# A change to a kernel

A Trainium2 kernel in raw Bass. Each change is traced through the code before it is run; then its result is given, and at the end why.

## The inputs

From the reference program:

~~~python
kernel_name = 'mk_adaln_ffn_d2_seqx_r4_bd91c2'
~~~

The reference program's inputs, by name, type and shape:

~~~text
x: float32 [128, 64, 1024]
cond_128: float32 [128, 128]
fside_S_0: float32 [64]
L0_cond_W0: float32 [128, 128]
L0_cond_b0: float32 [128]
L0_cond_W1: float32 [128, 128]
L0_cond_b1: float32 [128]
L0_cond_W2: float32 [128, 8]
L0_cond_b2: float32 [8]
L0_cond_weight: float32 [8, 64, 64, 1]
L0_cond_bias_k: float32 [8, 64]
L0_ffn_W_base: float32 [1024, 1024]
L0_ffn_b_base: float32 [1024]
L0_ffn_W_gate: float32 [8, 1024]
L0_ffn_W_thr: float32 [1, 1024]
L0_ffn_b_thr: float32 [1]
L0_ffn_A: float32 [8, 16, 1024]
L0_ffn_B: float32 [8, 1024, 16]
L1_cond_weight: float32 [64, 16, 9]
L1_cond_c_weight: float32 [64, 128]
L1_ffn_gate_w: float32 [8, 1024]
L1_ffn_base_w: float32 [1024, 1024]
L1_ffn_base_b: float32 [1024]
L1_ffn_lora_A: float32 [8, 16, 1024]
L1_ffn_lora_B: float32 [8, 1024, 16]
~~~

## The kernel

This version passes the check below. Parts that the changes do not touch are left out, as marked.

~~~python
import concourse.bass as bass
from concourse import mybir
from contextlib import ExitStack
F32 = mybir.dt.float32
F32R = mybir.dt.float32r
U32 = mybir.dt.uint32
ALU = mybir.AluOpType
ACT = mybir.ActivationFunctionType
AX = mybir.AxisListType
P = 128
C = 64
H = 1024
KT = H // P
HB = 512
# ... lines 15 to 17 left out
G, GC = 4, 16
TAPS, REACH = 9, 4
BR = 8
Q = H // BR
EIGHTHS = ((0, 3), (3, 6), (6, 8))
BANK0 = tuple(a * H // BR for a, _ in EIGHTHS)
UP_EIGHTHS = (0, 1, 2, 6, 3, 4, 5, 7)
BANKN = tuple((b - a) * H // BR for a, b in EIGHTHS)
NW = H + NAG[0]
BG = P // GC
SHIFT_ROWS = ((0, 112), (112, P - 1))
SHIFTS = 16 * len(SHIFT_ROWS)
STORE0 = 16 * (1 + BG)
# ... lines 31 to 37 stand in the diff
CH = H // NC
def bcast(ap, axis, n):
    v = ap.unsqueeze(axis)
    shape = list(v.shape)
    shape[axis] = n
    return v.broadcast_to(shape)
def build(nc, x, condw, condr, mixw, l0w, l0b, l0B, convw, l1w, l1b, l1B, out):
    NT = x.shape[0]
    STEPS = NT // P
    STORED0 = STORE0 * (STEPS // 2)
    x1 = nc.dram_tensor("x1_scratch", [NT, H], F32).ap()
    x1b = nc.dram_tensor("x1_block_scratch", [NT, H], F32).ap()
    rows = nc.dram_tensor("row_scratch", [2, STEPS, P], F32).ap()
    atts = nc.dram_tensor("att_scratch", [2, STEPS, MODES], F32).ap()
    with ExitStack() as ctx:
        def sb(name, shape, dt=F32):
            return ctx.enter_context(nc.sbuf_tensor(name, shape, dt))
        def sem(name):
            return ctx.enter_context(nc.semaphore(name))
        stage = sb("stage", [P, KT, NW])
        Whi, Wlo = sb("Whi", [P, KT, NW], F32R), sb("Wlo", [P, KT, NW], F32R)
        Bhi, Blo = sb("Bhi", [P, 2, H], F32R), sb("Blo", [P, 2, H], F32R)
        CT = sb("CT", [P, G, 2, 2, P], F32R)
        shifted = sb("shifted", [P, 2, HB])
        bias = sb("bias", [P, H])
        Xraw = sb("Xraw", [P, 2, H])
        Xhi, Xlo = sb("Xhi", [P, H], F32R), sb("Xlo", [P, H], F32R)
        Y = sb("Y", [P, H])
        Yhi, Ylo = sb("Yhi", [P, 2, H], F32R), sb("Ylo", [P, 2, H], F32R)
        res = sb("res", [P, 2, H])
        outb = sb("outb", [P, 2, H])
        row = sb("row", [P, 2, P])
        attb = sb("attb", [P, STEPS, MODES])
        mixbuf = sb("mixbuf", [P, 2, MODES * C])
        mixT, prod = (mixbuf[:, i, :].rearrange("p (k o) -> p k o", k=MODES) for i in range(2))
        side = mixbuf[:, :, :]
        agg = sb("agg", [P, C])
        M = sb("M", [P, 2, P], F32R)
# ... lines 76 to 78 left out
        ident = sb("ident", [P, P])
        iota = sb("iota", [P, E_])
        small = sb("small", [P, 64])
        idx = sb("idx", [P, E_], U32)
        nmax, den, rec = small[:, 0:1], small[:, 2:4], small[:, 4:6]
        texp, wsum, guard, rguard = small[:, 6:7], small[:, 7:8], small[:, 8:9], small[:, 9:10]
        nbthr, m8 = small[:, 10:11], small[:, 16:24]
        eg, adapted, wrelu, wts = small[:, 24:32], small[:, 32:40], small[:, 40:48], small[:, 48:56]
        diff, idxf, e2, s2, r2 = small[:, 1:2], small[:, 56:58], small[:, 58:59], small[:, 59:60], small[:, 60:61]
        hot2, hot12 = small[:, 24:32], small[:, 32:40]
# ... lines 89 to 94 stand in the diff
        conds = outb[:, 1, 0:condw.shape[1]]
# ... lines 96 to 108 stand in the diff
        craw = flat[:, H:H + G * 2 * P].rearrange("p (g w n) -> p g w n", g=G, w=2)
        b0raw = outb[:, 0, :]
        cond_in, condr_in, mix_in = sem("cond_in"), sem("condr_in"), sem("mix_in")
        b0_in, bias_in = sem("b0_in"), sem("bias_in")
        w_in = [sem(f"w_in{k}") for k in range(KT)]
# ... lines 114 to 119 stand in the diff
        base_tile = sem("base_tile")
        x_loaded = [sem(f"x_loaded{p}") for p in range(2)]
        g_loaded = [sem(f"g_loaded{p}") for p in range(2)]
        r_loaded = [sem(f"r_loaded{p}") for p in range(2)]
        row_loaded = [sem(f"row_loaded{p}") for p in range(2)]
        stored = [sem(f"stored{p}") for p in range(2)]
        side_zero, side_out, side_in, y_sum = sem("side_zero"), sem("side_out"), [sem(f"side_in{h}") for h in range(2)], sem("y_sum")
        x_hi, x_lo = sem("x_hi"), sem("x_lo")
        prod_ready, agg_ready, m_hi, m_lo = sem("prod_ready"), sem("agg_ready"), sem("m_hi"), sem("m_lo")
        mixed, y_part, y_chunk, yhi_half, ylo_half = sem("mixed"), sem("y_part"), sem("y_chunk"), sem("yhi_half"), sem("ylo_half")
        base_done, ag_copied = sem("base_done"), sem("ag_copied")
        nmax_ready, exp_ready, gate0 = sem("nmax_ready"), sem("exp_ready"), sem("gate0")
        m8_ready, diff_ready, exp2_ready, gate1 = sem("m8_ready"), sem("diff_ready"), sem("exp2_ready"), sem("gate1")
        hw_ready, tr_done, ht_hi, ht_lo = sem("hw_ready"), sem("tr_done"), sem("ht_hi"), sem("ht_lo")
        wts_ready, up_done = sem("wts_ready"), sem("up_done")
        res_ready, rest_added, o_done = sem("res_ready"), sem("rest_added"), sem("o_done")
        def as_f32(ap):
            return ap.bitcast(F32)
# ... lines 138 to 157 left out
        def _(sp):
            def load_x(j, par, layer):
                n = 2 * j + par
                if layer == 0:
                    sp.dma_start(Xraw[:, par, 0:H], x[bass.ds(n * P, P), :]).then_inc(x_loaded[par], 16)
                else:
                    sp.dma_start(Xraw[:, par, :], x1b[bass.ds((n - STEPS) * P, P), :]).then_inc(g_loaded[par], 16)
                sp.dma_start(row[:, par, :], rows[layer, bass.ds(n - layer * STEPS, 1), :].rearrange("a t -> (a t)")
                             .partition_broadcast(P)).then_inc(row_loaded[par], 16)
            sp.dma_start(conds, condw).then_inc(cond_in, 16)
            sp.dma_start(Xraw[:, 0, 0:H], x[0:P, :]).then_inc(x_loaded[0], 16)
# ... lines 169 to 192 stand in the diff
                n = 2 * j + par
                if lay2 is not None:
                    sp.wait_ge(x_hi, n + 1)
                    sp.wait_ge(x_lo, n + 1)
                    if lay == 0:
                        sp.wait_ge(res_ready, n + 1)
                    sp.wait_ge(y_chunk, NC * n + NC)
                    if lay2 == 1:
                        sp.wait_ge(stored[par], STORE0 * (j - STEPS // 2 + 2))
# ... lines 202 to 209 stand in the diff
                        to = craw[r * GC:(r + 1) * GC, :, :, :].rearrange("p g w (t o) -> p g w t o", o=GC)
                        t0, t1 = max(0, r - REACH), min(BR, r + REACH + 1)
                        u0 = t0 + REACH - r
                        sp.dma_start(to[:, :, 0, t0:t1, :], convw[:, :, u0:u0 + t1 - t0, :]).then_inc(conv_in, 16)
                        if r < REACH:
                            t0, t1, u0 = r + REACH, BR, 0
                        else:
                            t0, t1, u0 = 0, r - REACH + 1, BR + REACH - r
                        sp.dma_start(to[:, :, 1, t0:t1, :], convw[:, :, u0:u0 + t1 - t0, :]).then_inc(conv_in, 16)
                if isinstance(j, int) and n == STEPS - 1:
                    sp.dma_start(bias[:, :], l1b.partition_broadcast(P)).then_inc(bias_in, 16)
# ... lines 221 to 225 left out
                if isinstance(j, int) and n in (1, STEPS - 2):
                    if n > 1:
                        sp.wait_ge(s_hi, 3)
                        sp.wait_ge(s_loP, 2)
                    for k in range(0, KT // 2) if n == 1 else range(KT // 2, KT):
                        sp.dma_start(stage[:, k, 0:H + NAG[1]], l1w.rearrange("(p k) n -> p k n", p=P)[:, k, :])\
                            .then_inc(w_in[k], 16)
                if lay1 == 1:
                    sp.dma_start(res[:, 1 - par, :], x1[bass.ds((n + 1 - STEPS) * P, P), :])\
                        .then_inc(r_loaded[1 - par], 16)
            def shift(j, par, h):
                m = 2 * j + par - STEPS
                sp.wait_ge(side_out, NC * m + NC)
                if isinstance(m, int) and m == 0:
# ... lines 240 to 244 left out
            def store(j, par, layer):
# ... lines 246 to 248 left out
                sp.dma_start(to[bass.ds((n - layer * STEPS) * P, P), :], outb[:, par, :]).then_inc(stored[par], 16)
                if layer == 0:
                    blocks = x1b[bass.ds(n * P, P), :].rearrange("(r i) (b q) -> b i r q", r=BR, b=BG)
                    for b in range(BG):
                        sp.dma_start(blocks[b], outb[b * GC:(b + 1) * GC, par, :].rearrange("p (r q) -> p r q", r=BR))\
                            .then_inc(stored[par], 16)
            run(sp, step)
            store(STEPS - 1, 1, 1)
            for par in range(2):
# ... lines 258 to 263 stand in the diff
                               pattern=[[-1, P]], channel_multiplier=1).then_inc(consts, 1)
            for e in range(E_):
# ... lines 266 to 271 stand in the diff
                pool.wait_ge(w_hi, KT * layer + k + 1)
                w = H + NAG[layer]
                for i in range(PIECES):
                    piece = slice(i * w // PIECES, (i + 1) * w // PIECES)
                    last = pool.tensor_tensor(Wlo[:, k, piece], stage[:, k, piece], as_f32(Whi[:, k, piece]),
                                              ALU.subtract)
                last.then_inc(w_loP, 1)
            def low_x(j, par, layer):
                n = 2 * j + par
                w = H // PIECES
                pool.wait_ge(x_hi, n + 1)
                for i in range(PIECES):
                    piece = slice(i * w, (i + 1) * w)
# ... lines 285 to 294 stand in the diff
                n = 2 * j + par
                if layer == 0:
                    pool.wait_ge(x_loaded[par], 16 * (j + 1))
                    if not (isinstance(j, int) and j == 0):
                        pool.wait_ge(o_done, n - 1)
                    for i in range(PIECES):
                        r = slice(i * BR // PIECES, (i + 1) * BR // PIECES)
                        last = pool.tensor_tensor(res[:, par, :].rearrange("p (r q) -> p r q", r=BR)[:, r, :],
                                                  Xraw[:, par, 0:H].rearrange("p (q r) -> p r q", r=BR)[:, r, :],
                                                  bias[:, :].rearrange("p (r q) -> p r q", r=BR)[:, r, :], ALU.add)
                    last.then_inc(res_ready, 1)
                else:
                    if isinstance(j, int) and n == STEPS:
                        pool.wait_ge(bias_in, 32)
                    pool.wait_ge(r_loaded[par], 16 * (j - STEPS // 2 + 1))
                    for i in range(PIECES):
                        piece = slice(i * H // PIECES, (i + 1) * H // PIECES)
                        last = pool.tensor_tensor(res[:, par, piece], res[:, par, piece], bias[:, piece], ALU.add)
                    last.then_inc(res_ready, 1)
            residual(0, 0, 0)
            def step(j, par, lay0, lay, lay1, lay2):
# ... lines 316 to 323 stand in the diff
                        split_lo(k, 1)
                if lay2 is not None:
                    low_x(j + 1, par, lay2)
                if isinstance(j, int) and n == STEPS - 1:
                    for k in range(KT // 2 + 1, KT, 2):
                        split_lo(k, 1)
                if lay1 is not None:
                    residual(*after(j, par), lay1)
                if isinstance(j, int) and n == 1:
                    pool.wait_ge(s_hi, 2)
                    pool.tensor_tensor(Blo[:, 1, :], b1raw, as_f32(Bhi[:, 1, :]), ALU.subtract).then_inc(s_loP, 1)
                    pool.wait_ge(s_hi, 3)
                    pool.tensor_tensor(CT[:, :, 1, :, :], craw, as_f32(CT[:, :, 0, :, :]), ALU.subtract)\
                        .then_inc(s_loP, 1)
# ... lines 338 to 344 stand in the diff
                n = 2 * j + par
                if layer == 0:
                    act.wait_ge(x_loaded[par], 16 * (j + 1))
                else:
                    act.wait_ge(g_loaded[par], 16 * (j - STEPS // 2 + 1))
                if not (isinstance(n, int) and n == 0):
                    act.wait_ge(mixed, NC * n)
                nc.scalar.copy(Xhi[:, :], Xraw[:, par, :]).then_inc(x_hi, 1)
            def high_m(n):
                act.wait_ge(agg_ready, n + 1)
                nc.scalar.copy(M[0:C, 0, 0:C], agg[0:C, :])
                nc.scalar.copy(M[C:P, 0, C:P], agg[C:P, :]).then_inc(m_hi, 1)
            def split_y(j, par, layer, halves):
                n = 2 * j + par
                if 0 in halves and not (isinstance(j, int) and j == 0):
                    act.wait_ge(base_done, n - 1)
                for h in halves:
                    if layer == 0:
                        act.wait_ge(y_chunk, NC * n + 2 * h + 2)
                    else:
                        act.wait_ge(y_sum, 2 * (n - STEPS) + h + 1)
                    nc.scalar.copy(Yhi[:, par, h * HB:(h + 1) * HB], Y[:, h * HB:(h + 1) * HB])\
                        .then_inc(yhi_half, 1)
            def copy_side(j, par, chunks):
                m = 2 * j + par - STEPS
                for c in chunks:
                    act.wait_ge(y_chunk, NC * (m + STEPS) + c + 1)
                    if c == 0:
                        if isinstance(m, int) and m == 0:
                            act.wait_ge(agg_ready, STEPS)
# ... lines 375 to 379 left out
            def split_w(k, layer):
                act.wait_ge(w_in[k], 16 * (layer + 1))
                if layer:
                    if k < KT - 1:
                        act.wait_ge(base_tile, k + 1)
                    else:
# ... lines 386 to 396 stand in the diff
                                     accum_out=sum2[:, a:a + 1]).then_inc(act_cond, 1)
            act.wait_ge(consts, 3)
# ... lines 399 to 410 stand in the diff
            def step(j, par, lay0, lay, lay1, lay2):
                n = 2 * j + par
                last_of_0 = isinstance(j, int) and n == STEPS - 1
                if lay0 is not None:
                    weigh(*before(j, par), lay0)
                if lay1 == 0:
                    split_y(*after(j, par), 0, range(0, 1))
                    if lay2 is not None:
                        high_x(j + 1, par, lay2)
                    if lay0 is not None:
                        high_ht(*before(j, par))
                    split_y(*after(j, par), 0, range(1, 2))
                    if lay2 == 0:
                        high_m(n + 2)
                elif last_of_0:
                    split_w(0, 1)
                    split_w(1, 1)
                    copy_side(*after(j, par), range(0, 2))
                    split_w(2, 1)
                    copy_side(*after(j, par), range(2, NC))
                    split_w(3, 1)
                    high_ht(*before(j, par))
                    high_x(j + 1, par, lay2)
                    split_w(4, 1)
                    split_y(*after(j, par), 1, range(0, 1))
                    split_w(5, 1)
                    split_w(6, 1)
                    split_y(*after(j, par), 1, range(1, 2))
                    split_w(7, 1)
                elif lay1 == 1:
                    copy_side(*after(j, par), range(NC))
                    high_ht(*before(j, par))
                    if lay2 is not None:
                        high_x(j + 1, par, lay2)
                    split_y(*after(j, par), 1, range(2))
                else:
                    high_ht(*before(j, par))
                if isinstance(j, int) and n == 1:
                    act.wait_ge(l1s_in, 16)
                    nc.scalar.copy(Bhi[:, 1, :], b1raw).then_inc(s_hi, 1)
                    act.wait_ge(conv_in, 16 * 2 * BR)
                    nc.scalar.copy(CT[:, :, 0, :, :], craw).then_inc(s_hi, 1)
# ... lines 453 to 470 left out
        def _(dve):
            def mixing_matrix(n):
                nc.vector.tensor_tensor(prod, mixT, bcast(attv(n), 2, C), ALU.mult)\
                    .then_inc(prod_ready, 1)
                dve.wait_ge(prod_ready, n + 1)
                if not (isinstance(n, int) and n == 0):
                    dve.wait_ge(m_hi, n)
                nc.vector.tensor_reduce(agg[:, :], prod.rearrange("p k o -> p o k"), AX.X, ALU.add)\
                    .then_inc(agg_ready, 1)
            def low_m(n):
                dve.wait_ge(agg_ready, n + 1)
                dve.wait_ge(m_hi, n + 1)
                nc.vector.tensor_tensor(M[0:C, 1, 0:C], agg[0:C, :], as_f32(M[0:C, 0, 0:C]), ALU.subtract)
                nc.vector.tensor_tensor(M[C:P, 1, C:P], agg[C:P, :], as_f32(M[C:P, 0, C:P]), ALU.subtract)\
                    .then_inc(m_lo, 1)
            def attv(n):
                if isinstance(n, int):
                    return attb[:, n, :]
# ... lines 489 to 496 stand in the diff
                    if not (isinstance(n, int) and n == 0):
                        dve.wait_ge(yhi_half, 2 * n + (h - 1 if layer == 0 else 0))
                    if layer == 0:
                        bank = psT[:, c % 2, :].rearrange("p (b s n) -> p b s n", b=2, s=2)
                        y = Y[:, c * CH:(c + 1) * CH].rearrange("p (b n) -> p b n", b=2)
                        nc.vector.tensor_tensor(y, bank[:, :, 0, :], bcast(row[:, par, :], 1, 2), ALU.add).then_inc(y_part, 1)
                        dve.wait_ge(y_part, NC * n + c + 1)
                        nc.vector.tensor_tensor(y, bank[:, :, 1, :], y, ALU.add).then_inc(y_chunk, 1)
                    else:
                        bank = psT[:, c % 2, :].rearrange("p (b s t o) -> p b s t o", b=2, s=2, t=BR)
                        y = Y[:, :].rearrange("p (t b o) -> p b t o", t=BR, b=BG)[:, 2 * c:2 * c + 2]
                        add = bcast(row[:, par, c * 2 * GC:(c + 1) * 2 * GC].rearrange("p (b o) -> p b o", b=2), 2, BR)
                        nc.vector.tensor_tensor(y, bank[:, :, 0], add, ALU.add).then_inc(y_chunk, 1)
            def add_shifted(j, par, h):
                m = 2 * j + par - STEPS
                dve.wait_ge(side_in[h], SHIFTS * (m + 1))
                dve.wait_ge(y_chunk, NC * (m + STEPS) + NC)
                y = Y[:, h * HB:(h + 1) * HB]
                nc.vector.tensor_tensor(y, shifted[:, h, :], y, ALU.add).then_inc(y_sum, 1)
            def split_y(j, par, layer, halves):
                n = 2 * j + par
                for h in halves:
                    dve.wait_ge(yhi_half, 2 * n + h + 1)
                    nc.vector.tensor_tensor(Ylo[:, par, h * HB:(h + 1) * HB], Y[:, h * HB:(h + 1) * HB],
                                            as_f32(Yhi[:, par, h * HB:(h + 1) * HB]), ALU.subtract)\
                        .then_inc(ylo_half, 1)
            def split_w(k, layer):
                dve.wait_ge(w_hi, KT * layer + k + 1)
                w = H + NAG[layer]
                nc.vector.tensor_tensor(Wlo[:, k, 0:w], stage[:, k, 0:w], as_f32(Whi[:, k, 0:w]), ALU.subtract)\
                    .then_inc(w_lo, 1)
            def add_rest(j, par):
                n = 2 * j + par
                r0, r1 = EIGHTHS[2]
                rest = res[:, par, r0 * Q:r1 * Q]
                dve.wait_ge(res_ready, n + 1)
                nc.vector.tensor_tensor(rest, psB[:, 3 * par + 2, 0:BANKN[2]], rest, ALU.add).then_inc(rest_added, 1)
            def emit(j, par, layer):
# ... lines 535 to 537 left out
                if not (isinstance(j, int) and j == 0):
                    dve.wait_ge(stored[par], STORE0 * j if layer == 0 else STORED0 + 16 * (j - STEPS // 2))
                to = outb[:, par, :].rearrange("p (r q) -> p r q" if layer == 0 else "p (q r) -> p r q", r=BR)
                for b, (r0, r1) in enumerate(EIGHTHS):
                    if b < 2:
                        product = psB[:, 3 * par + b, 0:BANKN[b]].rearrange("p (r q) -> p r q", q=Q)
                    else:
                        product = psB[:, 3 * par:3 * par + 2, BANKN[0]:HB]
                    last = nc.vector.tensor_tensor(
                        to[:, r0:r1, :], product,
                        res[:, par, :].rearrange("p (r q) -> p r q", r=BR)[:, r0:r1, :], ALU.add)
                last.then_inc(o_done, 1)
            dve.wait_ge(condr_in, 16)
            dve.wait_ge(mm_cond, 4)
            nc.vector.tensor_tensor(lg, psG[0:STEPS, 128:144].rearrange("p (a k) -> p a k", a=2),
# ... lines 553 to 588 stand in the diff
                nc.vector.tensor_reduce(nmax, logits, AX.X, ALU.max, negate=True).then_inc(nmax_ready, 1)
                dve.wait_ge(exp_ready, n + 1)
                nc.vector.tensor_scalar(den[:, 1:2], texp, 1.0, 8.0, ALU.add, ALU.mult).then_inc(gate0, 1)
                dve.wait_ge(gate0, g + 1)
                nc.vector.reciprocal(rec, den).then_inc(gate0, 1)
                dve.wait_ge(gate0, g + 2)
                nc.vector.tensor_scalar(adapted, eg, rec[:, 0:1], rec[:, 1:2], ALU.mult, ALU.subtract)\
                    .then_inc(gate0, 1)
                dve.wait_ge(gate0, g + 3)
                nc.vector.tensor_scalar(wrelu, adapted, 0.0, 0.0, ALU.max, ALU.add, accum_out=wsum).then_inc(gate0, 1)
                dve.wait_ge(gate0, g + 4)
                nc.vector.scalar_tensor_tensor(guard, wsum, 0.0, wsum, ALU.is_equal, ALU.add).then_inc(gate0, 1)
                dve.wait_ge(gate0, g + 5)
                nc.vector.reciprocal(rguard, guard).then_inc(gate0, 1)
                dve.wait_ge(gate0, g + 6)
                return nc.vector.tensor_scalar(wts, wrelu, rguard, 2.0, ALU.mult, ALU.mult)
            def gates1(j, par, logits):
# ... lines 606 to 609 left out
                nc.vector.tensor_tensor(diff, m8[:, 1:2], m8[:, 0:1], ALU.subtract).then_inc(diff_ready, 1)
# ... lines 611 to 614 left out
                nc.vector.tensor_scalar(s2, e2, 1.0, None, ALU.add).then_inc(gate1, 1)
                dve.wait_ge(gate1, g + 3)
                nc.vector.reciprocal(r2, s2).then_inc(gate1, 1)
                nc.vector.tensor_scalar(hot2, iota[:, :], idxf[:, 1:2], e2, ALU.is_equal, ALU.mult).then_inc(gate1, 1)
                dve.wait_ge(gate1, g + 5)
                nc.vector.scalar_tensor_tensor(hot12, iota[:, :], idxf[:, 0:1], hot2, ALU.is_equal, ALU.add)\
                    .then_inc(gate1, 1)
                dve.wait_ge(gate1, g + 6)
                return nc.vector.tensor_scalar(wts, hot12, r2, 2.0, ALU.mult, ALU.mult)
            def weigh(j, par, layer):
                n = 2 * j + par
                w = NAG[layer]
                bank = psB[:, 3 * par + 2, BANKN[2]:BANKN[2] + w]
# ... lines 628 to 632 left out
                if not (isinstance(n, int) and n == 0):
                    dve.wait_ge(tr_done, n)
                nc.vector.tensor_tensor(hw[:, :].rearrange("p (e r) -> p e r", e=E_),
                                        ag[:, 0:ER].rearrange("p (e r) -> p e r", e=E_),
                                        bcast(wts, 2, R_), ALU.mult).then_inc(hw_ready, 1)
            def low_ht(j, par):
                n = 2 * j + par
                dve.wait_ge(ht_hi, n + 1)
                nc.vector.tensor_tensor(HTlo[:, :], turned(par), as_f32(HThi[:, :]), ALU.subtract).then_inc(ht_lo, 1)
            def step(j, par, lay0, lay, lay1, lay2):
                n = 2 * j + par
# ... lines 644 to 649 stand in the diff
                        mixing_matrix(n + 2)
                    evacuate_y(*after(j, par), 0, range(2, 3))
                    split_y(*after(j, par), 0, range(0, 1))
                    evacuate_y(*after(j, par), 0, range(3, NC))
                    if lay0 is not None:
                        low_ht(*before(j, par))
                        add_rest(*before(j, par))
                    split_y(*after(j, par), 0, range(1, 2))
                    if lay2 == 0:
                        low_m(n + 2)
                    if lay0 is not None:
                        emit(*before(j, par), lay0)
                elif last_of_0:
                    evacuate_y(*after(j, par), 1, range(NC))
                    split_w(0, 1)
                    split_w(2, 1)
# ... lines 666 to 668 left out
                    split_y(*after(j, par), 1, range(0, 1))
                    emit(*before(j, par), lay0)
                    add_shifted(*after(j, par), 1)
                    split_y(*after(j, par), 1, range(1, 2))
                elif lay1 == 1:
                    evacuate_y(*after(j, par), 1, range(0, 2))
                    if isinstance(j, int) and n == STEPS:
                        split_w(4, 1)
                    evacuate_y(*after(j, par), 1, range(2, NC))
                    if isinstance(j, int) and n == STEPS:
                        split_w(6, 1)
# ... lines 680 to 683 left out
                    split_y(*after(j, par), 1, range(0, 1))
                    add_shifted(*after(j, par), 1)
                    split_y(*after(j, par), 1, range(1, 2))
# ... lines 687 to 696 left out
        def _(pe):
            mm = nc.tensor.matmul
            def mix(j, par, layer, c):
                n = 2 * j + par
                if c == 0:
# ... lines 702 to 706 left out
                    elif isinstance(j, int) and n == STEPS:
                        pe.wait_ge(s_hi, 3)
                        pe.wait_ge(s_loP, 2)
                if layer == 1 and not (isinstance(j, int) and n == STEPS and c < 2):
                    pe.wait_ge(side_out, NC * (n - STEPS) + c - 1)
                elif not (isinstance(n, int) and n == 0 and c < 2):
                    pe.wait_ge(y_chunk, NC * n + c - 1)
                for t in range(2):
# ... lines 715 to 717 left out
                    if layer == 0:
                        mm(to, Xhi[:, xs], M[:, :, :].rearrange("p s n -> p (s n)"), start=True, stop=False)
                        last = mm(to[:, 0:P], Xlo[:, xs], M[:, 0, :], start=False, stop=True)
                    else:
                        hi, lo = (CT[:, k % G, s, :, :].rearrange("p w n -> p (w n)") for s in range(2))
                        mm(to, Xhi[:, xs], hi, start=True, stop=False)
                        mm(to, Xhi[:, xs], lo, start=False, stop=False)
                        last = mm(to, Xlo[:, xs], hi, start=False, stop=True)
                last.then_inc(mixed, 1)
            def base(j, par, layer, k):
                n = 2 * j + par
                if k % (KT // 2) == 0:
                    pe.wait_ge(yhi_half, 2 * n + 1 + 2 * k // KT)
                    pe.wait_ge(ylo_half, 2 * n + 1 + 2 * k // KT)
                if k == 0 and not (isinstance(j, int) and j == 0):
# ... lines 733 to 739 stand in the diff
                        cols = BANKN[b] + (NAG[layer] if b == 2 else 0)
                        last = mm(psB[:, 3 * par + b, 0:cols], y, w[:, k, BANK0[b]:BANK0[b] + cols],
                                  start=(k == 0 and y is yh and w is Whi), stop=(k == KT - 1 and y is yl))
                if isinstance(j, int) and n == STEPS - 1 and k < KT - 1:
                    last.then_inc(base_tile, 1)
                if k == KT - 1:
                    last.then_inc(base_done, 1)
            def turn(j, par):
                n = 2 * j + par
                pe.wait_ge(hw_ready, n + 1)
                if isinstance(n, int) and n == 0:
                    pe.wait_ge(consts, 1)
                mm(turned(par), hw[:, :], ident[:, :], start=True, stop=True, is_transpose=True).then_inc(tr_done, 1)
            def up(j, par, layer):
                n = 2 * j + par
                if isinstance(n, int) and n == 0:
                    pe.wait_ge(s_hi, 1)
                    pe.wait_ge(s_lo, 1)
                pe.wait_ge(ht_hi, n + 1)
                pe.wait_ge(ht_lo, n + 1)
                for y, w in ((HThi, Bhi), (HThi, Blo), (HTlo, Bhi)):
                    for b in range(2):
                        last = mm(psB[:, 3 * par + b, :], y[:, :], w[:, layer, b * HB:(b + 1) * HB],
                                  start=False, stop=(y is HTlo), skip_group_check=True)
                last.then_inc(up_done, 1)
            pe.wait_ge(cond_in, 16)
            mm(psG[:, 0:P], w0s, emb, start=True, stop=True).then_inc(mm_cond, 1)
            for a in range(2):
                last = mm(psT[0:STEPS, 0, a * C:(a + 1) * C], emb[:, a * STEPS:(a + 1) * STEPS], cws,
                          start=True, stop=True)
            last.then_inc(mm_cond, 1)
            pe.wait_ge(act_cond, 1)
            mm(psW[:, 0:P], w1s, h0, start=True, stop=True).then_inc(mm_cond, 1)
            pe.wait_ge(act_cond, 2)
            for a in range(2):
# ... lines 775 to 782 stand in the diff
                first = isinstance(j, int) and j == 0 and par == 0
                mix_after = MIX_AFTER_FIRST if first else CONV_AFTER if lay1 == 1 else MIX_AFTER
                for k in range(KT):
                    base(j, par, lay, k)
                    if k == TURN_AFTER[lay] and lay0 is not None:
                        turn(*before(j, par))
                    for c in range(NC):
# ... lines 790 to 797 left out
def kernel(**inputs):
# ... lines 799 to 802 left out
    def rq(w):
        return w.reshape(*w.shape[:-1], Q, BR).swapaxes(-1, -2).reshape(w.shape)
    def up(w):
        return rq(w).reshape(ER, BR, Q)[:, UP_EIGHTHS, :].reshape(ER, H)
    arrays = {
        "x": a["x"].reshape(-1, H),
# ... lines 809 to 811 left out
        "condr": np.concatenate([a["L0_cond_bias_k"].reshape(-1), a["L0_cond_b2"], a["fside_S_0"], a["L0_ffn_b_thr"]]),
        "mixw": a["L0_cond_weight"][..., 0].transpose(2, 0, 1),
        "l0w": np.concatenate([rq(a["L0_ffn_W_base"].T), a["L0_ffn_A"].reshape(ER, H).T, a["L0_ffn_W_gate"].T,
                               a["L0_ffn_W_thr"].T], axis=1),
        "l0b": rq(a["L0_ffn_b_base"]),
        "l0B": up(a["L0_ffn_B"].transpose(0, 2, 1).reshape(ER, H)),
        "convw": a["L1_cond_weight"].reshape(G, GC, GC, TAPS)[..., ::-1].transpose(2, 0, 3, 1),
        "l1w": np.concatenate([rq(a["L1_ffn_base_w"].T), a["L1_ffn_lora_A"].reshape(ER, H).T,
                               a["L1_ffn_gate_w"].T], axis=1),
        "l1b": rq(a["L1_ffn_base_b"]),
        "l1B": up(a["L1_ffn_lora_B"].transpose(0, 2, 1).reshape(ER, H)),
# ... lines 823 to 825 left out
    for name, v in arrays.items():
        v = np.ascontiguousarray(v)
        feeds[f"in_{name}"] = v
        args.append(nc.dram_tensor(f"in_{name}", v.shape, mybir.dt.from_np(v.dtype), kind="ExternalInput").ap())
    out = nc.dram_tensor("out", (a["x"].shape[0] * C, H), F32, kind="ExternalOutput").ap()
# ... lines 831 to 833 left out
~~~

## The check

Each version is built for the chip and then run in the instruction-level simulator with its race detector on. The run must end, and the outputs must be finite and agree with the reference within bounds. A version can fail by a data race, a semaphore race, a deadlock, NaN or inf, wrong values, a read of memory that it has not written, or a refusal by the build. The simulator fills memory that was never written with NaN and refuses most reads of bytes that still belong to an earlier tile.

## Change 1, to the kernel above

~~~diff
--- before.py
+++ after.py
@@ -31,7 +31,9 @@
 MODES = 8
 MIX_AFTER = (0, 1, 2, 3)
 CONV_AFTER = (0, 1, 2, 2)
-MIX_AFTER_FIRST = (1, 3, 4, 5)
+MIX_AFTER_FIRST = (3, 4, 5, 6)
+LOW_W = ((2, 3, 4, 5), (0, 2, 4, 6))
+LOW_W_POOL = ((0, 1, 6, 7), (1, 3, 5, 7))
 TURN_AFTER, UP_AFTER = (4, 2), (5, 3)
 PIECES = 4
 NC = 4
@@ -89,6 +91,8 @@
         psB = ctx.enter_context(nc.psum_tensor("psB", [P, 6, HB], F32))
         psT = ctx.enter_context(nc.psum_tensor("psT", [P, 2, HB], F32))
         psG, psW = psB[:, 0, :], psB[:, 1, :]
+        att0_bank, att_turned_bank = psB[:, 3, 0:MODES], psB[0:2 * MODES, 4, 0:STEPS]
+        arow_bank, row0_bank = psB[0:STEPS, 5, 0:P], psB[:, 2, 0:P]
         def turned(par):
             return psB[:, 3 * par + 2, BANKN[2]:BANKN[2] + P]
         h0, h1 = Y[:, 0:P], Y[:, P:2 * P]
@@ -96,13 +100,16 @@
         w0s, emb, w1s = (conds[:, k * P:(k + 1) * P] for k in range(3))
         w2s, cws = conds[:, 3 * P:3 * P + MODES], conds[:, 3 * P + MODES:3 * P + MODES + C]
         b0s, b1s = conds[:, 456:457], conds[:, 457:458]
-        condrs = Y[:, 2 * P:2 * P + condr.shape[0]]
-        mixbs = condrs[0:STEPS, 0:MODES * C].rearrange("p (k o) -> p k o", k=MODES)
-        b2s, cbs = condrs[0:STEPS, 512:520], condrs[0:STEPS, 520:584]
-        bthrs = condrs[:, 584:585]
-        lg, ex, att = (Y[0:STEPS, k:k + 16].rearrange("p (a k) -> p a k", a=2) for k in (900, 916, 932))
-        nmx2, sum2, rec2 = Y[0:STEPS, 948:950], Y[0:STEPS, 950:952], Y[0:STEPS, 952:954]
-        aprod = outb[0:STEPS, 0, :].rearrange("p (a k o) -> p a k o", a=2, k=MODES)
+        condrs = Y[:, 2 * P:2 * P + condr.shape[0] - MODES * C]
+        b2s, cbs = condrs[0:STEPS, 0:8], condrs[0:STEPS, 8:72]
+        bthrs = condrs[:, 72:73]
+        lg, ex, att = (res[0:STEPS, 1, k:k + 16].rearrange("p (a k) -> p a k", a=2) for k in (900, 916, 932))
+        nmx2, sum2, rec2 = (res[0:STEPS, 1, k:k + 2] for k in (948, 950, 952))
+        att_flat = res[0:STEPS, 1, 932:948]
+        half_ones = res[0:1, 1, 0:2 * P].rearrange("p (a n) -> p a n", a=2)
+        one_row = res[0:1, 1, 2 * P:3 * P]
+        bias_diag = res[0:2 * MODES, 1, 3 * P:4 * P]
+        att_turned = res[0:2 * MODES, 1, 4 * P:4 * P + STEPS]
         arow, crow = outb[0:STEPS, 1, 768:896], outb[0:STEPS, 1, 896:1024]
         flat = stage[:, KT - 2:KT, :].rearrange("p k n -> p (k n)")
         b1raw = flat[:, 0:H]
@@ -114,6 +121,7 @@
         l1s_in, conv_zero, conv_in = sem("l1s_in"), sem("conv_zero"), sem("conv_in")
         ident_zero, consts = sem("ident_zero"), sem("consts")
         mm_cond, act_cond, dve_cond = sem("mm_cond"), sem("act_cond"), sem("dve_cond")
+        diag_zero, diag_in, row0_ready = sem("diag_zero"), sem("diag_in"), sem("row0_ready")
         cond_out, att_in = sem("cond_out"), sem("att_in")
         w_hi, w_lo, w_loP = sem("w_hi"), sem("w_lo"), sem("w_loP")
         s_hi, s_lo, s_loP = sem("s_hi"), sem("s_lo"), sem("s_loP")
@@ -169,24 +177,22 @@
             def load_w(ks):
                 for k in ks:
                     sp.dma_start(stage[:, k, 0:NW - 1], l0w[k * P:(k + 1) * P, :]).then_inc(w_in[k], 16)
-            load_w(range(0, 1))
-            sp.wait_ge(dve_cond, 4)
+            load_w(range(0, 4))
+            sp.wait_ge(dve_cond, 6)
             sp.dma_start(atts.rearrange("a s k -> s a k"), att).then_inc(cond_out, 16)
-            load_w(range(1, 2))
+            sp.dma_start(Xraw[:, 1, 0:H], x[P:2 * P, :]).then_inc(x_loaded[1], 16)
             sp.wait_ge(cond_out, 16)
             for a in range(2):
                 sp.dma_start(attb[a * C:(a + 1) * C, :, :].rearrange("p s k -> p (s k)"),
                              atts[a].rearrange("s k -> (s k)").partition_broadcast(C)).then_inc(att_in, 16)
-            sp.wait_ge(dve_cond, 6)
+            load_w(range(4, 5))
+            sp.wait_ge(dve_cond, 8)
             sp.dma_start(rows[0], arow).then_inc(cond_out, 16)
             sp.dma_start(rows[1], crow).then_inc(cond_out, 16)
-            load_w(range(2, 3))
+            load_w(range(5, 6))
             sp.wait_ge(cond_out, 48)
-            for par in range(2):
-                sp.dma_start(row[:, par, :], rows[0, par, :].partition_broadcast(P)).then_inc(row_loaded[par], 16)
-            load_w(range(3, 5))
-            sp.dma_start(Xraw[:, 1, 0:H], x[P:2 * P, :]).then_inc(x_loaded[1], 16)
-            load_w(range(5, KT))
+            sp.dma_start(row[:, 1, :], rows[0, 1, :].partition_broadcast(P)).then_inc(row_loaded[1], 16)
+            load_w(range(6, KT))
             sp.dma_start(b0raw, l0B).then_inc(b0_in, 16)
             sp.dma_start(bias[:, :], l0b.partition_broadcast(P)).then_inc(bias_in, 16)
             def step(j, par, lay0, lay, lay1, lay2):
@@ -202,8 +208,8 @@
                     load_x(j + 1, par, lay2)
                 if lay == 0 and isinstance(j, int) and n == 0:
                     sp.wait_ge(w_hi, KT)
-                    sp.wait_ge(w_lo, KT // 2)
-                    sp.wait_ge(w_loP, KT // 2)
+                    sp.wait_ge(w_lo, len(LOW_W[0]))
+                    sp.wait_ge(w_loP, len(LOW_W_POOL[0]))
                     sp.dma_start(b1raw, l1B).then_inc(l1s_in, 16)
                     sp.wait_ge(conv_zero, 1)
                     for r in range(BR):
@@ -258,6 +264,7 @@
                 sp.wait_ge(stored[par], STORED0 + 16 * (STEPS // 2))
         @block.gpsimd
         def _(pool):
+            pool.memset(bias_diag, 0.0).then_inc(diag_zero, 1)
             pool.memset(ident[:, :], 0.0).then_inc(ident_zero, 1)
             pool.wait_ge(ident_zero, 1)
             pool.affine_select(out=ident[:, :], in_=ident[:, :], compare_op=ALU.not_equal, fill=1.0, base=0,
@@ -266,6 +273,10 @@
                 last = pool.memset(iota[:, e:e + 1], float(e))
             last.then_inc(consts, 1)
             pool.memset(as_f32(M[:, :, :]), 0.0)
+            pool.memset(one_row, 1.0)
+            for a in range(2):
+                for b in range(2):
+                    pool.memset(half_ones[:, a, b * C:(b + 1) * C], 1.0 if a == b else 0.0)
             pool.memset(stage[:, :, NW - 1:NW], 0.0).then_inc(consts, 1)
             pool.memset(shifted[:, :, :], 0.0).then_inc(side_zero, 1)
             def split_lo(k, layer):
@@ -285,10 +296,10 @@
                     last = pool.tensor_tensor(Xlo[:, piece], Xraw[:, par, piece], as_f32(Xhi[:, piece]), ALU.subtract)
                 last.then_inc(x_lo, 1)
             low_x(0, 0, 0)
-            for k in range(1, KT // 2, 2):
+            for k in LOW_W_POOL[0][:2]:
                 split_lo(k, 0)
             low_x(0, 1, 0)
-            for k in range(KT // 2 + 1, KT, 2):
+            for k in LOW_W_POOL[0][2:]:
                 split_lo(k, 0)
             pool.wait_ge(bias_in, 16)
             def residual(j, par, layer):
@@ -316,8 +327,10 @@
                 n = 2 * j + par
                 if isinstance(j, int) and n == 0:
                     pool.wait_ge(w_hi, KT)
-                    pool.wait_ge(w_lo, KT // 2)
-                    pool.wait_ge(w_loP, KT // 2)
+                    pool.wait_ge(w_lo, len(LOW_W[0]))
+                    pool.wait_ge(w_loP, len(LOW_W_POOL[0]))
+                    pool.wait_ge(mm_cond, 8)
+                    pool.wait_ge(cond_out, 48)
                     pool.memset(craw, 0.0).then_inc(conv_zero, 1)
                 if isinstance(j, int) and n == STEPS - 1:
                     for k in range(1, KT // 2, 2):
@@ -338,7 +351,11 @@
             run(pool, step)
         @block.scalar
         def _(act):
-            act.dma_start(condrs, condr.partition_broadcast(P)).then_inc(condr_in, 16)
+            act.dma_start(condrs, condr[MODES * C:].partition_broadcast(P)).then_inc(condr_in, 16)
+            act.wait_ge(diag_zero, 1)
+            for a in range(2):
+                act.dma_start(bias_diag[a * MODES:(a + 1) * MODES, a * C:(a + 1) * C],
+                              condr[0:MODES * C].rearrange("(k o) -> k o", k=MODES)).then_inc(diag_in, 16)
             for a in range(2):
                 act.dma_start(mixT[a * C:(a + 1) * C, :, :], mixw).then_inc(mix_in, 16)
             def high_x(j, par, layer):
@@ -386,11 +403,11 @@
                         act.wait_ge(base_done, STEPS)
                 w = H + NAG[layer]
                 nc.scalar.copy(Whi[:, k, 0:w], stage[:, k, 0:w]).then_inc(w_hi, 1)
+            high_x(0, 0, 0)
             act.wait_ge(mm_cond, 1)
             nc.scalar.activation(h0, psG[:, 0:P], ACT.Gelu, bias=b0s).then_inc(act_cond, 1)
             act.wait_ge(mm_cond, 3)
             nc.scalar.activation(h1, psW[:, 0:P], ACT.Gelu, bias=b1s).then_inc(act_cond, 1)
-            high_x(0, 0, 0)
             act.wait_ge(dve_cond, 2)
             for a in range(2):
                 nc.scalar.activation(ex[:, a, :], lg[:, a, :], ACT.Exp, bias=nmx2[:, a:a + 1],
@@ -399,12 +416,14 @@
             for k in range(2):
                 split_w(k, 0)
             high_m(0)
-            for k in range(2, KT // 2):
+            for k in range(2, 3):
                 split_w(k, 0)
             split_y(0, 0, 0, range(2))
             high_x(0, 1, 0)
+            for k in range(3, 5):
+                split_w(k, 0)
             high_m(1)
-            for k in range(KT // 2, KT):
+            for k in range(5, KT):
                 split_w(k, 0)
             act.wait_ge(b0_in, 16)
             nc.scalar.copy(Bhi[:, 0, :], b0raw).then_inc(s_hi, 1)
@@ -489,8 +508,10 @@
                 return attb[:, bass.ds(n, 1), :].rearrange("p a k -> p (a k)")
             def evacuate_y(j, par, layer, chunks):
                 n = 2 * j + par
-                if 0 in chunks:
-                    dve.wait_ge(row_loaded[par], 16 * (j + 1))
+                if 0 in chunks and isinstance(n, int) and n == 0:
+                    dve.wait_ge(row0_ready, 1)
+                elif 0 in chunks:
+                    dve.wait_ge(row_loaded[par], 16 * (j + par))
                 for c in chunks:
                     h = c // 2
                     dve.wait_ge(mixed, NC * n + c + 1)
@@ -553,36 +574,37 @@
                                     bcast(b2s[:, 0:E_], 1, 2), ALU.add).then_inc(dve_cond, 1)
             dve.wait_ge(dve_cond, 1)
             nc.vector.tensor_reduce(nmx2, lg, AX.X, ALU.max, negate=True).then_inc(dve_cond, 1)
-            dve.wait_ge(act_cond, 4)
-            nc.vector.reciprocal(rec2, sum2).then_inc(dve_cond, 1)
-            dve.wait_ge(dve_cond, 3)
-            nc.vector.tensor_tensor(att, ex, bcast(rec2, 2, MODES), ALU.mult).then_inc(dve_cond, 1)
-            dve.wait_ge(dve_cond, 4)
-            for a in range(2):
-                last = nc.vector.tensor_tensor(aprod[:, a], mixbs, bcast(att[:, a, :], 2, C), ALU.mult)
-            last.then_inc(dve_cond, 1)
-            dve.wait_ge(dve_cond, 5)
-            for a in range(2):
-                nc.vector.tensor_reduce(arow[:, a * C:(a + 1) * C], aprod[:, a].rearrange("p k o -> p o k"),
-                                        AX.X, ALU.add)
             nc.vector.tensor_tensor(crow.rearrange("p (a o) -> p a o", a=2),
                                     psT[0:STEPS, 0, 0:P].rearrange("p (a o) -> p a o", a=2),
                                     bcast(cbs, 1, 2), ALU.add).then_inc(dve_cond, 1)
             nc.vector.tensor_scalar(nbthr, bthrs, -1.0, None, ALU.mult).then_inc(dve_cond, 1)
+            dve.wait_ge(act_cond, 4)
+            nc.vector.reciprocal(rec2, sum2).then_inc(dve_cond, 1)
+            dve.wait_ge(dve_cond, 5)
+            nc.vector.tensor_tensor(att, ex, bcast(rec2, 2, MODES), ALU.mult).then_inc(dve_cond, 1)
+            dve.wait_ge(mix_in, 32)
+            dve.wait_ge(mm_cond, 5)
+            nc.vector.tensor_tensor(prod, mixT, bcast(att0_bank, 2, C), ALU.mult).then_inc(prod_ready, 1)
+            dve.wait_ge(mm_cond, 6)
+            nc.vector.tensor_copy(att_turned, att_turned_bank).then_inc(dve_cond, 1)
+            dve.wait_ge(prod_ready, 1)
+            nc.vector.tensor_reduce(agg[:, :], prod.rearrange("p k o -> p o k"), AX.X, ALU.add).then_inc(agg_ready, 1)
+            dve.wait_ge(mm_cond, 7)
+            nc.vector.tensor_copy(arow, arow_bank).then_inc(dve_cond, 1)
+            low_m(0)
+            dve.wait_ge(mm_cond, 8)
+            nc.vector.tensor_copy(row[:, 0, :], row0_bank).then_inc(row0_ready, 1)
+            evacuate_y(0, 0, 0, range(3))
+            split_y(0, 0, 0, range(1))
+            evacuate_y(0, 0, 0, range(3, NC))
+            split_w(2, 0)
+            split_y(0, 0, 0, range(1, 2))
             dve.wait_ge(att_in, 32)
-            dve.wait_ge(mix_in, 32)
-            mixing_matrix(0)
-            low_m(0)
-            split_w(0, 0)
-            evacuate_y(0, 0, 0, range(NC))
-            split_y(0, 0, 0, range(2))
             mixing_matrix(1)
-            split_w(2, 0)
+            split_w(3, 0)
             low_m(1)
-            for k in range(KT // 2, KT, 2):
+            for k in range(4, 6):
                 split_w(k, 0)
-            dve.wait_ge(s_hi, 1)
-            nc.vector.tensor_tensor(Blo[:, 0, :], b0raw, as_f32(Bhi[:, 0, :]), ALU.subtract).then_inc(s_lo, 1)
             def gates0(j, par, logits):
                 n = 2 * j + par
                 g = 6 * n
@@ -644,6 +666,9 @@
                 last_of_0 = isinstance(j, int) and n == STEPS - 1
                 if lay0 is not None:
                     weigh(*before(j, par), lay0)
+                if isinstance(j, int) and n == 1:
+                    dve.wait_ge(s_hi, 1)
+                    nc.vector.tensor_tensor(Blo[:, 0, :], b0raw, as_f32(Bhi[:, 0, :]), ALU.subtract).then_inc(s_lo, 1)
                 if lay1 == 0:
                     evacuate_y(*after(j, par), 0, range(0, 2))
                     if lay2 == 0:
@@ -733,7 +758,8 @@
                     pe.wait_ge(o_done, n - 1)
                 if isinstance(j, int) and n in (0, STEPS):
                     pe.wait_ge(w_hi, KT * layer + k + 1)
-                    pe.wait_ge(w_loP if k % 2 else w_lo, KT // 2 * layer + k // 2 + 1)
+                    sem, order = (w_lo, LOW_W) if k in LOW_W[layer] else (w_loP, LOW_W_POOL)
+                    pe.wait_ge(sem, KT // 2 * layer + order[layer].index(k) + 1)
                 yh, yl = Yhi[:, par, k * P:(k + 1) * P], Ylo[:, par, k * P:(k + 1) * P]
                 for y, w in ((yh, Whi), (yh, Wlo), (yl, Whi)):
                     for b in range(3):
@@ -775,8 +801,17 @@
                 last = mm(psG[0:STEPS, 128 + a * E_:128 + (a + 1) * E_], h1[:, a * STEPS:(a + 1) * STEPS], w2s,
                           start=True, stop=True)
             last.then_inc(mm_cond, 1)
+            pe.wait_ge(consts, 3)
             pe.wait_ge(dve_cond, 6)
-            pe.wait_ge(consts, 3)
+            for a in range(2):
+                last = mm(att0_bank, half_ones[:, a, :], att[0:1, a, :], start=(a == 0), stop=(a == 1))
+            last.then_inc(mm_cond, 1)
+            mm(att_turned_bank, att_flat, ident[0:STEPS, 0:STEPS], start=True, stop=True).then_inc(mm_cond, 1)
+            pe.wait_ge(diag_in, 32)
+            pe.wait_ge(dve_cond, 7)
+            mm(arow_bank, att_turned, bias_diag, start=True, stop=True).then_inc(mm_cond, 1)
+            pe.wait_ge(dve_cond, 8)
+            mm(row0_bank, one_row, arow[0:1, :], start=True, stop=True).then_inc(mm_cond, 1)
             for c in range(NC):
                 mix(0, 0, 0, c)
             def step(j, par, lay0, lay, lay1, lay2):
~~~

### Trace

1. Hunks, in order.
   - Constants: `MIX_AFTER_FIRST`, `LOW_W` and `LOW_W_POOL`.
   - New PSUM views: `att0_bank` (bank 3), `att_turned_bank` (4), `arow_bank` (5), `row0_bank` (2).
   - `condrs` shrinks inside `Y`. `lg`, `ex`, `att` and the small vectors move to `res[:, 1]`, beside `half_ones`, `one_row`, `bias_diag` and `att_turned`. `aprod` goes.
   - Semaphores `diag_zero`, `diag_in` and `row0_ready` are new.
   - SP: loads are reordered, `dve_cond` thresholds become 6 and 8, and the row 0 load is dropped.
   - Pool: new memsets, a new low-weight order, and added waits on `mm_cond` and `cond_out`.
   - ACT: diagonal DMAs, `high_x` earlier, split order.
   - DVE: prologue rewritten, row wait changed, `Blo[:, 0]` moved to step n = 1.
   - PE: `base` picks its semaphore from the tables, and four products are added.

2. `dve_cond` counted along the DVE stream: lg 1, nmx2 2, crow 3, nbthr 4, rec2 5, att 6, att_turned 7, arow 8. ACT's exponent waits for 2. `att` waits for 5, so `rec2` is complete. SP stores `att` at 6 and `arow`/`crow` at 8. PE waits for 6, 7 and 8. Each threshold names its producer, and one engine makes all the increments.

3. `mm_cond` on PE: 1, 2 (`cws`), 3, 4 (`w2s`), then att0 5, att_turned 6, arow 7, row0 8. DVE waits 5 before `prod`, 6 before `att_turned`, 7 before `arow`, 8 before `row[:, 0, :]`. `crow` reads psT after the earlier wait for 4, which covers 2.

4. Is the new algebra the old sum?
   - `half_ones[:, a, :]` is one on columns a*64 to a*64+63, so att0 gives partition p the eight weights of att[0, p // 64]. That is what `attb[:, 0, :]` held.
   - `att_flat` against the identity gives [16, STEPS].
   - `bias_diag[a*8+k, a*64+o]` holds bias[k, o], so `arow[s, a*64+o]` is the sum over k of att[s,a,k]*bias[k,o], as `aprod` with its reduction gave.
   - `one_row` with `arow[0:1, :]` copies tile 0's row to 128 partitions.
   
   The values agree up to fp32 rounding.

5. Who fills the operands first? `bias_diag` is zeroed, `diag_zero` releases two ACT DMAs, and PE waits `diag_in` 32. The `one_row` and `half_ones` memsets carry no increment, but the stage memset behind them on Pool raises `consts` to 3. They lie in partition 0, served by core 0, and the Trainium skill's "GPSIMD Engine Reference" says a core takes the next instruction after its own share and completion needs all cores. So `consts` 3 covers them. The off-diagonal bias blocks keep their zeros.

6. Do the `res[:, 1]` regions overlap? 0:256, 256:384, 384:512, 512:512+STEPS, then 900 to 954. `emb` is 128 columns holding two groups of STEPS, so STEPS is at most 64 and 576 is the limit. They are disjoint. The first later writer is Pool's `residual(0, 1, 0)` in step 0. It follows `mm_cond` 8 (PE reads, and the DVE and ACT uses before them) and `cond_out` 48 (SP's `att` store). `residual(0, 0, 0)` touches only parity 0. The reuse is covered.

7. PSUM: could PE and DVE or ACT meet in one bank? DVE reads bank 3 while PE may write bank 4, then reads 4. Bank 5 is written after `dve_cond` 7, bank 2 after 8. `mix` reuses psT bank 0 after `crow` (3 of 8). `base` for n = 0 writes bank 2 only after `yhi_half` 1, which needs y_chunk 2, itself behind `row0_ready` on DVE. Banks 3 to 5 wait for n = 1. The first `base` product uses start, so old bits are cleared for the bank; the Trainium skill's "PSUM — Partial Sum Buffer" states that clear as whole-bank. That holds for the `up` products, which rely on columns 384:512 being clear.

8. Does Y lose live data? Chunk 0 overwrites `h0`/`h1`, read by PE before `mm_cond` 4. Chunk 1 overwrites `condrs` at 256:329, whose last readers ended by `dve_cond` 4, and DVE has waited for 5. Fine.

9. Row counts: `row_loaded[0]` now receives its first 16 from the load for n = 2. At n = 2, j = 1, the wait is 16*(1+0) = 16. At n = 1 it is 16*(0+1) = 16, from SP's load after `cond_out` 48. At n = 3 it is 32. For the last pair, parity 0 waits 16*j with j reloads, parity 1 waits 16*(j+1). Layer 1 uses the same count. The reload of `row[:, 0]` follows y_chunk 4. The formula is exact.

10. Low weights: DVE makes 2, 3, 4, 5 for layer 0, Pool makes 0, 1, 6, 7. `base` k=2 waits `w_lo` 1, k=5 waits 4, k=0 waits `w_loP` 1, k=7 waits 4. In layer 1, k=6 waits `w_lo` 8 and k=7 `w_loP` 8. Local name `sem` in `base` shadows the helper only there. `b1raw` and `craw` still wait for all four of each.

11. Can the prologue cycle?
    - ACT `split_w(0)`, `split_w(1)` need loads issued at once; `high_m(0)` needs `agg_ready` 1, which DVE gives without ACT beyond `act_cond` 4.
    - `low_m(0)` then completes and `mix(0)` runs. DVE evacuates chunks 0 to 2, then needs `yhi_half` 1, which ACT gives after `split_w(2)` and y_chunk 2. ACT's second half needs y_chunk 4, and DVE evacuates chunk 3 next.
    - `high_x(0,1,0)` waits mixed 4, then splits 3 and 4, then `high_m(1)` with `agg_ready` 2 from DVE.
    - DVE's `split_w(3)` needs `w_hi` 4, before `high_m(1)` on ACT, and `low_m(1)` then gets `m_hi` 2. Pool's splits 6 and 7 follow `x_hi` 2.
    - PE's `base` k=3 then needs `w_lo` 2 and the first `mix` of n = 1 needs `m_lo` 2; neither waits on PE beyond mixed 4. The remaining mixes come at k = 4, 5, 6, within KT.
    
    No loop closes.

12. Is M overwritten early? `high_m(1)` is still behind `high_x(0,1,0)` and mixed 4 on ACT, and `low_m(1)` is behind `m_hi` 2. The new order keeps that protection.

13. `Blo[:, 0]` in step 1: `b0raw` is `outb[:, 0]`, first overwritten by `emit(0, 0)`, later in the same DVE step. `s_hi` 1 means ACT also has read it. PE's `up(0, 0)` waits `s_lo` 1. Before it DVE runs `weigh(0, 0)`, which needs the base of tile 0 and not `up`, so it can arrive. With `aprod` gone, the `b0raw` DMA meets no earlier user of that half.

14. Weighing: the riskiest new access is Pool's overwrite of `res[:, 1]` while prologue constants lie there; `pool.wait_ge(mm_cond, 8)` with `pool.wait_ge(cond_out, 48)` closes it. Operands start at partition 0 for the engines, and each DVE instruction has one PSUM input. The left-out lines (the heads of `evacuate_y` and `mix`) are unchanged. The forecast is a pass.

Verdict before the run: it passes the check (chance of passing: 88 in 100).

### Result

The version passed the check.

## Why change 1 passed

A near version failed with a data race:

~~~text
RaceCondition: Single-core race (core 0)
WRITE(Y) without proper synchronization with prior op READ(Y) that updates cond_out to 16, but this WRITE only waited on cond_out >= 0. The prior op is SDMA packets on HWDGE queue of SP (qSPDynamicHW) engines 0,1,2,3,4,5,6,7,8,9,10,11,12,13,14,15 (#6 on engine 0).
Prior Instruction I-59 :  SP DMACopy wait:S[dve_cond]>=6 out=[dt.float32@att_scratch_set:[[8, 64], [512, 2], [1, 8]]] in=[dt.float32@Y_set+932:[[1024, 64], [8, 2], [1, 8]]] queue=qSPDynamicHW mode=Copy oob_is_err=True cce_op=AluOpType.bypass single_packet=False ant_dge_precooked=False  update:S[cond_out]+=16
[cut]
~~~

From that version to this one:

~~~diff
--- before.py
+++ after.py
@@ -104,7 +104,7 @@
         b2s, cbs = condrs[0:STEPS, 0:8], condrs[0:STEPS, 8:72]
         bthrs = condrs[:, 72:73]
-        lg, ex, att = (Y[0:STEPS, k:k + 16].rearrange("p (a k) -> p a k", a=2) for k in (900, 916, 932))
-        nmx2, sum2, rec2 = Y[0:STEPS, 948:950], Y[0:STEPS, 950:952], Y[0:STEPS, 952:954]
-        att_flat = Y[0:STEPS, 932:948]
+        lg, ex, att = (res[0:STEPS, 1, k:k + 16].rearrange("p (a k) -> p a k", a=2) for k in (900, 916, 932))
+        nmx2, sum2, rec2 = (res[0:STEPS, 1, k:k + 2] for k in (948, 950, 952))
+        att_flat = res[0:STEPS, 1, 932:948]
         half_ones = res[0:1, 1, 0:2 * P].rearrange("p (a n) -> p a n", a=2)
         one_row = res[0:1, 1, 2 * P:3 * P]
@@ -331,4 +331,5 @@
                     pool.wait_ge(w_loP, len(LOW_W_POOL[0]))
                     pool.wait_ge(mm_cond, 8)
+                    pool.wait_ge(cond_out, 48)
                     pool.memset(craw, 0.0).then_inc(conv_zero, 1)
                 if isinstance(j, int) and n == STEPS - 1:
~~~

The easiest break is the attention scratch. SP stores `att` to `atts` from `dve_cond` 6 while the engines run on, so `att` must stay intact until that DMA has read it.

In the near version `att` lay at `Y` columns 932:948. The message names that store (in=`Y_set+932`) and a WRITE(Y) that waited on `cond_out >= 0`. The writer is not printed. It is likely DVE's `evacuate_y(0, 0, 0, range(3, NC))`, whose chunk 3 covers columns 768:1024.

The old kernel also kept `att` in `Y`. There `dve.wait_ge(att_in, 32)` stood before `evacuate_y`, and SP issued the `att_in` loads only after `cond_out` 16. The new prologue puts that wait after all four chunks.

This version moves `att` to `res[:, 1]`, whose next writer is Pool's `residual(0, 1, 0)` in step 0. Before it Pool runs `pool.wait_ge(cond_out, 48)`, the full count of three stores at 16 each. `mm_cond` 8 covers the PE reads and the engine work before them, but not SP's DMA.

The deciding rule, from the message and the skill's DMA page, is that a later engine write has to be ordered after the DMA's access, and a wait on the full completion count does that.

On a chip. No chip run of this version is shown, and a pass in the simulator leaves that open.

The trace in hindsight. Step 6 decided it: it found the next writer of `res[:, 1]` and named both waits; step 14 called this access the riskiest. It did not say that the old `att_in` wait had guarded `Y` and had moved.

Step 14 has two false phrases and one that is too wide. "Operands start at partition 0 for the engines" holds for the newly placed operands, but `low_m(0)` and `high_m(0)` in the same prologue also work on `M[C:P, ...]` and `agg[C:P, :]`, which start at partition 64. "each DVE instruction has one PSUM input": `reciprocal(rec2, sum2)` and the `att` product read none; the limit of at most one still holds. "The left-out lines (the heads of `evacuate_y` and `mix`) are unchanged": the head of `evacuate_y` is printed and changed, from `row_loaded` to `row0_ready` for tile 0.

Steps 11 and 13 lean on left-out waits in `mix` and `weigh`; the pass settles those for the simulator.

To carry over. When a prologue is reordered so that a DMA-completion wait comes later, list the buffers which that wait also guarded. For each buffer that an outgoing DMA of SP still reads, find the next engine instruction that writes it and the wait on a full completion count that it follows, its own or another engine's.
